# A change to a kernel

A Trainium2 kernel in Tile for eight cores. Each change is traced through the code before it is run; then its result is given, and at the end why.

## The inputs

From the reference program:

~~~python
kernel_name = 'mk_cond_resid_d1_seqx_r2_372cbf'
_drawn_inputs = setup_float32
def setup_float32(seed: int=0):
    np.random.seed(seed)
    _w = jnp.asarray
    def _rec_inputs():
        import jax
        import jax.numpy as jnp
        _rk = jax.random.key(0)
        x = -0.0003929 + 0.9999 * jax.random.normal(jax.random.fold_in(_rk, 1), (128, 128, 512), jnp.float32)
        _lenS = 128 - jax.random.randint(jax.random.fold_in(_rk, 7), (128,), 0, max(1, 128 // 4) + 1, jnp.int32)
        _lenS2 = 128 - jax.random.randint(jax.random.fold_in(_rk, 8), (128,), 0, max(1, 128 // 4) + 1, jnp.int32)
        cond_1024 = 0.00782532 + 1.00527 * jax.random.normal(jax.random.fold_in(_rk, 11), (128, 512), jnp.float32)
        return (x, cond_1024)
    x, cond_1024 = _rec_inputs()
    def _L0_cond_setup():
        import jax, jax.numpy as jnp
        import numpy as np
        EPS = 1e-08
        key = jax.random.key(0)
        ks = jax.random.split(key, 8)
        B, S, D, H = (8, 1024, 512, 512)
        scale = 1.0 / np.sqrt(D)
        return {'input_seq': jax.random.normal(ks[0], (B, S, D), dtype=jnp.float32), 'initial_hidden': jax.random.normal(ks[1], (B, H), dtype=jnp.float32), 'W_f': jax.random.normal(ks[2], (H, D), dtype=jnp.float32) * scale, 'b_f': jnp.zeros((H,), dtype=jnp.float32), 'W_i': jax.random.normal(ks[3], (H, D), dtype=jnp.float32) * scale, 'b_i': jnp.zeros((H,), dtype=jnp.float32), 'W_h': jax.random.normal(ks[4], (H, D), dtype=jnp.float32) * scale, 'b_h': jnp.zeros((H,), dtype=jnp.float32)}
    _L0_cond_all = _L0_cond_setup()
    _L0_cond_in = {k: v for k, v in _L0_cond_all.items() if k in ('W_f', 'b_f', 'W_i', 'b_i', 'W_h', 'b_h')}
    del _L0_cond_all
    return {'x': x, 'cond_1024': cond_1024, 'L0_cond_W_f': _L0_cond_in['W_f'], 'L0_cond_b_f': _L0_cond_in['b_f'], 'L0_cond_W_i': _L0_cond_in['W_i'], 'L0_cond_b_i': _L0_cond_in['b_i'], 'L0_cond_W_h': _L0_cond_in['W_h'], 'L0_cond_b_h': _L0_cond_in['b_h']}
def setup_float32(seed=0):
    import zlib
    import numpy as np
    out = dict(_drawn_inputs(seed))
    spreads = {'L0_cond_b_f': (0.0, 2.0), 'L0_cond_b_i': (0.0, 2.0), 'L0_cond_b_h': (0.0, 2.0)}
    factors = {'L0_cond_W_f': 3.734, 'L0_cond_W_i': 3.713}
    for name, (base, spread) in spreads.items():
        noise = np.random.default_rng([zlib.crc32(name.encode()), seed]).standard_normal(out[name].shape)
        drawn = base * np.exp(spread * noise) if base else spread * noise
        out[name] = jnp.asarray(drawn.astype(out[name].dtype))
    for name, factor in factors.items():
        out[name] = (out[name] * factor).astype(out[name].dtype)
    return out
def setup_inputs():
    return {k: jnp.asarray(v).astype(jnp.bfloat16) for k, v in setup_float32(0).items()}
~~~

## The kernel

This version passes the check below.

~~~python
import math
from concourse import mybir, bass, replica_groups as rg
from concourse.masks import make_identity, make_upper_triangular, make_lower_triangular
f32 = mybir.dt.float32
bf = mybir.dt.bfloat16
ALU = mybir.AluOpType
AF = mybir.ActivationFunctionType
ET = mybir.EngineType
EPS = 1e-8
K60 = 2.0 ** -60
CLAMP = 1e22
NBATCH = 16
CHUNKS = [
    [(0, 0, 256), (1, 0, 256), (0, 256, 512), (1, 256, 512)],
    [(2, 0, 512)],
    [(3, 0, 512)],
    [(4, 0, 512)],
    [(5, 0, 512)],
    [(6, 0, 512)],
    [(7, 0, 512)],
    [(8, 0, 512)],
    [(9, 0, 512)],
    [(10, 0, 512)],
    [(11, 0, 512)],
    [(12, 0, 512)],
    [(13, 0, 256)],
    [(13, 256, 512)],
    [(14, 0, 256)],
    [(14, 256, 512)],
    [(15, 0, 256)],
    [(15, 256, 384), (15, 384, 512)],
]
UNITS = [u for c in CHUNKS for u in c]
NU = len(UNITS)
NC = len(CHUNKS)
CHUNK_OF = {u: (c, i) for c, us in enumerate(CHUNKS) for i, u in enumerate(us)}
SEP = {c for c, us in enumerate(CHUNKS) if len(us) > 1 and us[0][0] == us[-1][0]}
SPLIT = list(range(NC - 5, NC))
NSEND = NC + sum(len(CHUNKS[c]) - 1 for c in SEP)
def chunk_shape(c):
    us = CHUNKS[c]
    return us[-1][0] - us[0][0] + 1, us[-1][2] - us[0][1]
ON_DVE = {('qr', 0), ('qr', 1), ('lr', 2), ('qr', 2), ('qr', 3), ('ux', 3), ('lr', 4), ('ux', 4), ('ux', 5), ('lr', 7), ('qr', 7), ('lr', 8), ('ux', 8), ('lr', 9), ('qr', 9), ('ux', 9), ('qr', 11), ('ux', 12), ('lr', 15), ('ux', 15), ('qr', 16), ('lr', 18), ('lr', 19), ('qr', 19), ('ux', 19), ('lr', 21), ('qr', 21), ('ux', 21)}
ON_POOL = {('B', 3), ('B', 4), ('V', 7), ('V', 8), ('B', 8), ('B', 9), ('V', 10), ('B', 10), ('V', 12), ('V', 14), ('V', 15), ('B', 16), ('V', 17), ('V', 18), ('V', 19), ('B', 20)}
UX_PE = [13, 14, 16, 18, 20]
OUT_ACT = [14, 16, 18, 20]
V_ACT = [1, 2, 4, 5, 6, 9, 11, 13, 20]
LEAD = [0, 1, 2, 3, 4, 5, 6, 7, 8, 9, 10, 11, 12, 13, 14, 15, 16, 17, 17, 19, 20, 21]
ORDER_HEAD = """
i.0 bias.0 f.1 exp.0 i.1 cl.0 bias.1 V.0 f.2 B.0 exp.1 i.2 E.0 cl.1 bias.2 N.0 V.1 f.3 ln.0 h.0 B.1 E.1 h.1 r.0 lr.0 q.0 i.3 N.1 exp.2 q.1 h.2 ln.1
qr.0 cl.2 h.3 q.2 V.2 lr.1 bias.3 r.1 B.2 bias.4 exp.3 qr.1 f.4 E.2 cl.3 N.2 V.3 ln.2 q.3 S3.0 B.3 i.4 ex.0 lr.2 r.2 E.3 S3.1 zu.0 exp.4 h.4 N.3 ux.0
qr.2 ln.3 cl.4 C.0 bias.5 out.0 ex.1 f.5 lr.3 q.4 r.3 V.4 zu.1 qr.3 S3.2 ux.1 C.1 i.5 ex.2 B.4 out.1 zu.2 h.5 exp.5 ux.2 E.4
"""
ORDER = """
C.2 S3.3 N.4 bias.6 ex.3 cl.5 f.6 out.2 ln.4 q.5 i.6 zu.3 V.5 lr.4 r.4 B.5 C.3 S3.4 exp.6 ux.3 qr.4 E.5 h.6 out.3 ex.4 N.5 send.0 bias.7 cl.6 f.7 ln.5
zu.4 q.6 V.6 C.4 lr.5 i.7 ux.4 r.5 B.6 out.4 h.7 qr.5 exp.7 E.6 N.6 S3.5 send.1 bias.8 cl.7 ln.6 f.8 q.7 V.7 B.7 ex.5 lr.6 i.8 E.7 r.6 zu.5 h.8 exp.8
qr.6 N.7 ux.5 S3.6 ln.7 cl.8 C.5 q.8 V.8 bias.9 ex.6 f.9 lr.7 B.8 out.5 r.7 S3.7 zu.6 send.2 i.9 ex.7 E.8 ux.6 qr.7 C.6 N.8 exp.9 h.9 zu.7 ln.8 cl.9
bias.10 ux.7 out.6 C.7 f.10 V.9 q.9 send.3 r.8 lr.8 B.9 i.10 out.7 qr.8 E.9 S3.8 exp.10 h.10 N.9 send.4 ex.8 cl.10 bias.11 V.10 q.10 f.11 ln.9 zu.8
B.10 ux.8 i.11 r.9 lr.9 qr.9 C.8 exp.11 E.10 S3.9 h.11 out.8 ex.9 N.10 send.5 bias.12 cl.11 ln.10 f.12 zu.9 q.11 V.11 lr.10 C.9 ux.9 i.12 r.10 B.11
out.9 qr.10 h.12 E.11 exp.12 N.11 send.6 S3.10 cl.12 bias.13 ln.11 q.12 f.13 V.12 B.12 ex.10 lr.11 E.12 i.13 r.11 zu.10 h.13 N.12 exp.13 ux.10 qr.11
S3.11 ln.12 cl.13 bias.14 q.13 C.10 ex.11 f.14 lr.12 out.10 V.13 zu.11 i.14 send.7 r.12 B.13 ux.11 E.13 h.14 exp.14 N.13 qr.12 C.11 cl.14 ln.13 bias.15
S3.12 out.11 V.14 f.15 q.14 ex.12 send.8 lr.13 Cx.13 B.14 i.15 r.13 E.14 h.15 exp.15 zu.12 qr.13 S3.13 N.14 bias.16 ex.13 C.12 ux.12 f.16 cl.15 out.12
ln.14 i.16 V.15 q.15 h.16 send.9 B.15 exp.16 zu.13 Cx.14 lr.14 r.14 E.15 bias.17 cl.16 C.13 N.15 qr.14 V.16 S3.14 ln.15 out.13 f.17 ex.14 lr.15 send.10
i.17 q.16 B.16 r.15 h.17 zu.14 exp.17 qr.15 S3.15 E.16 C.14 ex.15 cl.17 N.16 f.18 V.17 q.17 out.14 B.17 i.18 ln.16 zu.15 send.11 Cx.16 E.17 h.18 exp.18
ux.15 lr.16 N.17 C.15 r.16 cl.18 bias.19 ln.17 out.15 f.19 V.18 qr.16 send.12 B.18 S3.16 r.17 q.18 lr.17 i.19 E.18 ex.16 h.19 qr.17 N.18 exp.19 zu.16
S3.17 ln.18 cl.19 bias.20 C.16 q.19 V.19 f.20 ex.17 lr.18 i.20 r.18 B.19 h.20 zu.17 out.16 S3.18 qr.18 exp.20 E.19 Cx.18 C.17 ex.18 cl.20 bias.21
send.13 N.19 f.21 V.20 ux.17 q.20 i.21 ln.19 zu.18 h.21 B.20 out.17 C.18 exp.21 lr.19 r.19 send.14 out.18 E.20 S3.19 cl.21 N.20 Cx.20 send.15 V.21
ex.19 qr.19 B.21 q.21 ln.20 E.21 zu.19 r.20 lr.20 N.21 C.19 ux.19 ln.21 qr.20 S3.20 out.19 ex.20 lr.21 send.16 r.21 zu.20 S3.21 qr.21 ex.21 C.20 out.20
zu.21 pre.20 ux.21 C.21 out.21 send.17
"""
def input_shard_spec():
    ax = ("core_a", "core_b", "hbm")
    return {"x": (ax, None, None), "cond_1024": (ax, None)}
def kernel(tc, ins, outs):
    nc = tc.nc
    x, h0 = ins["x"], ins["cond_1024"]
    W = [ins["L0_cond_W_f"], ins["L0_cond_W_i"], ins["L0_cond_W_h"]]
    Bv = [ins["L0_cond_b_f"], ins["L0_cond_b_i"], ins["L0_cond_b_h"]]
    out = outs[0]
    out_r = out.rearrange("(r b) s d -> s r b d", r=8)
    pe, act, dve, pool = nc.tensor, nc.scalar, nc.vector, nc.gpsimd
    act.preload_act_table_set("natural_log_exp_and_others")
    with tc.tile_pool(name="const", bufs=1) as cp, tc.tile_pool(name="work", bufs=2) as wp, tc.tile_pool(
        name="ps", bufs=1, space=bass.MemoryType.PSUM
    ) as pp:
        recv = [cp.tile([128, 7, *chunk_shape(c)], bf, name=f"recv{c}") for c in range(NC)]
        WT = [cp.tile([128, 4, 512], bf, name=f"WT{g}") for g in range(3)]
        ident = cp.tile([128, 128], bf, name="ident")
        up = cp.tile([128, 128], bf, name="up")
        lo = cp.tile([128, 128], bf, name="lo")
        kb = cp.tile([128, 1], f32, name="kb")
        kr = cp.tile([128, 1], f32, name="kr")
        ones = cp.tile([128, 128], bf, name="ones")
        bias = cp.tile([128, 512], bf, name="bias")
        xs, qhs = {}, {}
        def load_x(b, eng=nc.sync):
            t = wp.tile([128, 512], bf, name="xt", bufs=8)
            eng.dma_start(out=t[:], in_=x[b])
            xs[b] = t
        def load_h(b):
            t = wp.tile([128, 1024], bf, name="qh", bufs=6)
            nc.sync.dma_start(out=t[:, 512:1024], in_=h0[b, :].partition_broadcast(128))
            qhs[b] = t
        T = {}
        def fi_dst(i, g):
            lead = LEAD[i]
            if g == 2:
                n = UNITS[i][0] if i < 4 else lead
                c0 = 0 if i < 4 else UNITS[lead][1]
                return T["cd", n][:, UNITS[i][1] - c0 : UNITS[i][2] - c0]
            c0 = UNITS[lead][1]
            cs = slice(UNITS[i][1] - c0, UNITS[i][2] - c0)
            return T["fi", lead][g][:, cs] if i == 2 else T["fi", lead][:, g, cs]
        def wt_(name, i, shape, dt, bufs):
            pad = [128, 2, 512] if len(shape) == 3 else [128, 512]
            T[name, i] = wp.tile(shape, dt, name=name, padded_shape=pad, bufs=bufs)
            return T[name, i]
        def x_T(b, n):
            t = cp.tile([128, 4, 128 * n], bf, name=f"xT{b}")
            for k in range(n):
                T["xT", b + k] = t[:, :, 128 * k : 128 * k + 128]
                T["xTo", b + k] = t[:].rearrange("p k s -> p (k s)")[:, 512 * k : 512 * k + 512].rearrange("p (o h) -> p o h", o=1)
            return t
        def load_xT(b):
            nc.sync.dma_start_transpose(out=x_T(b, 2)[:], in_=x[b : b + 2].rearrange("b s d -> (b s) d"))
        def e_T(b):
            tp = T["xtp", b] = pp.tile([128, 4, 128], bf, name="C", padded_shape=[128, 8, 128], bufs=2)
            for k in range(4):
                pe.transpose(tp[:, k], xs[b][:, 128 * k : 128 * k + 128], ident[:])
        def e_ev(b):
            act.copy(x_T(b, 1)[:], T["xtp", b][:])
        def e_alloc(i, gs=(0, 2)):
            if 0 in gs:
                if i == 2:
                    T["fi", i] = [pp.tile([128, 512], f32, name="C", bufs=2) for _ in range(2)]
                else:
                    T["fi", i] = pp.tile([128, 2, 512], f32, name="ps" if i in (0, 3) else "fi")
            if 2 in gs:
                T["cd", i] = pp.tile([128, 512], f32, name="cd", bufs=2)
        def bias_mm(dst, g, lo_, hi_, start, shared=False):
            pe.matmul(dst, lhsT=ones[32 * g : 32 * g + 1, :], rhs=bias[32 * g : 32 * g + 1, lo_:hi_], start=start, stop=shared or not start, skip_group_check=shared, tile_position=(32 * g, 0))
        def e_bias(i):
            b, lo_, hi_ = UNITS[i]
            if i > 3:
                hi_ = max(UNITS[j][2] for j in range(NU) if LEAD[j] == i)
                e_alloc(i)
                for g in range(2):
                    bias_mm(T["fi", i][:, g, 0 : hi_ - lo_], g, lo_, hi_, True, LEAD.count(i) > 1)
                bias_mm(T["cd", i][:, 0 : hi_ - lo_], 2, lo_, hi_, True, LEAD.count(i) > 1)
                return
            for g in range(2):
                bias_mm(fi_dst(i, g), g, lo_, hi_, False)
            if i < 2:
                e_alloc(i, (2,))
                bias_mm(T["cd", i][:], 2, 0, 512, True, True)
        def e_gate(i, g):
            b, lo_, hi_ = UNITS[i]
            first = i < 4 and g < 2
            shared = g == 2 if i < 4 else LEAD.count(LEAD[i]) > 1
            for k in range(4):
                pe.matmul(fi_dst(i, g), lhsT=T["xT", b][:, k], rhs=WT[g][:, k, lo_:hi_], start=first and k == 0, stop=not first and k == 3, skip_group_check=shared)
        def width(i):
            return UNITS[i][2] - UNITS[i][1]
        def e_exp(i):
            w = width(i)
            ac = wt_("ac", i, [128, 2, w], bf, 2)
            if i == 2:
                for g in range(2):
                    act.activation(ac[:, g], T["fi", i][g][:, 0:w], AF.Exp, scale=-1.0)
            else:
                c0 = UNITS[i][1] - UNITS[LEAD[i]][1]
                act.activation(ac[:], T["fi", LEAD[i]][:, :, c0 : c0 + w], AF.Exp, scale=-1.0)
        def e_cl(i):
            ac = T["ac", i]
            dve.tensor_scalar(ac[:], ac[:], CLAMP, None, ALU.min)
        def e_V(i):
            v = wt_("v", i, [128, width(i)], bf, 2)
            if i in V_ACT:
                act.activation(v[:], T["ac", i][:, 0], AF.Copy, bias=1.0, scale=EPS)
                return
            (pool if ("V", i) in ON_POOL else dve).tensor_scalar(v[:], T["ac", i][:, 0], EPS, 1.0, ALU.mult, ALU.add)
        def e_B(i):
            B = wt_("B", i, [128, width(i)], bf, 2)
            (pool if ("B", i) in ON_POOL else dve).tensor_tensor(B[:], T["ac", i][:, 1], T["v", i][:], ALU.mult)
        def e_E(i):
            ne = wt_("ne", i, [128, 2, width(i)], f32, 2)
            dve.scalar_tensor_tensor(ne[:, 1], T["ac", i][:, 0], 1.0, T["B", i][:], ALU.add, ALU.add)
        def e_N(i):
            ne = T["ne", i]
            dve.scalar_tensor_tensor(ne[:, 0], ne[:, 1], EPS, T["ac", i][:, 1], ALU.mult, ALU.add)
        def e_q(i):
            w = width(i)
            q = wt_("q", i, [128, w], bf, 2)
            dve.scalar_tensor_tensor(q[:], T["ac", i][:, 0], 1.0, fi_dst(i, 2), ALU.add, ALU.mult)
        def e_ln(i):
            lt = wt_("lt", i, [128, 2, width(i)], f32, 2)
            act.activation(lt[:], T["ne", i][:], AF.Ln, bias=kb[:, 0:1], scale=K60)
        def e_r(i):
            r = wt_("r", i, [128, width(i)], bf, 2)
            act.activation(r[:], T["lt", i][:, 1], AF.Exp, bias=kr[:, 0:1], scale=-1.0)
        def eng_of(name, i):
            return dve if (name, i) in ON_DVE else pool
        def e_lr(i):
            l = wt_("lr", i, [128, width(i)], bf, 2)
            eng_of("lr", i).tensor_tensor(l[:], T["lt", i][:, 0], T["lt", i][:, 1], ALU.subtract)
        def e_qr(i):
            b, lo_, hi_ = UNITS[i]
            eng_of("qr", i).tensor_tensor(qhs[b][:, lo_:hi_], T["q", i][:], T["r", i][:], ALU.mult)
        def e_S3(i):
            w = width(i)
            ps = T["ps", i] = pp.tile([128, 2, 512], f32, name="ps")
            pe.matmul(ps[:, 0, 0:w], lhsT=lo[:], rhs=T["lr", i][:], start=True, stop=True)
            pe.matmul(ps[:, 1, 0:w], lhsT=up[:], rhs=T["lr", i][:], start=True, stop=True)
        def e_ex(i):
            w = width(i)
            ex = wt_("ex", i, [128, 2, w], bf, 2)
            act.activation(ex[:], T["ps", i][:, :, 0:w], AF.Exp)
        def e_zu(i):
            b, lo_, hi_ = UNITS[i]
            t = wt_("zu", i, [128, 2, width(i)], bf, 2)
            qh = qhs[b][:].rearrange("p (t h) -> p t h", t=2)[:, :, lo_:hi_]
            dve.tensor_tensor(t[:], T["ex", i][:], qh, ALU.mult)
        def e_ux(i):
            b, lo_, hi_ = UNITS[i]
            y = wt_("ux", i, [128, width(i)], bf, 2)
            eng_of("ux", i).tensor_tensor(y[:], T["zu", i][:, 1], xs[b][:, lo_:hi_], ALU.add)
        def e_Cx(i):
            b, lo_, hi_ = UNITS[i]
            C = T["C", i] = pp.tile([128, 512], f32, name="C", bufs=2)
            pe.matmul(C[:, 0 : width(i)], lhsT=ident[:], rhs=xs[b][:, lo_:hi_], start=True, stop=False)
        def e_C(i):
            w = width(i)
            if i in UX_PE:
                C = T["C", i]
                pe.matmul(C[:, 0:w], lhsT=up[:], rhs=T["zu", i][:, 0], start=False, stop=False)
                pe.matmul(C[:, 0:w], lhsT=ident[:], rhs=T["zu", i][:, 1], start=False, stop=True)
                return
            C = T["C", i] = pp.tile([128, 512], f32, name="C", bufs=2)
            pe.matmul(C[:, 0:w], lhsT=up[:], rhs=T["zu", i][:, 0], start=True, stop=True)
        def e_out(i):
            w = width(i)
            c, k = CHUNK_OF[UNITS[i]]
            b, lo_, hi_ = UNITS[i]
            c0 = lo_ - CHUNKS[c][0][1]
            if c in SEP:
                os_[c, c0] = wp.tile([128, 1, w], bf, name=f"os{i}", bufs=1)
                dst = os_[c, c0][:, 0]
            else:
                if c not in os_ and width(i) == 512 and len(CHUNKS[c]) == 1:
                    os_[c] = T["xTo", b]
                if c not in os_:
                    os_[c] = wp.tile([128, *chunk_shape(c)], bf, name=f"ot{c}", bufs=1)
                dst = os_[c][:, b - CHUNKS[c][0][0], c0 : c0 + w]
            if i not in UX_PE:
                dve.tensor_tensor(dst, T["C", i][:, 0:w], T["ux", i][:], ALU.add)
            elif i in OUT_ACT:
                act.copy(dst, T["C", i][:, 0:w])
            else:
                dve.tensor_copy(dst, T["C", i][:, 0:w])
        os_ = {}
        tps = {}
        def load_wT(g, hf):
            nc.sync.dma_start_transpose(out=WT[g][:, :, 256 * hf : 256 * hf + 256], in_=W[g][256 * hf : 256 * hf + 256])
        def load_b(g):
            pool.dma_start(out=bias[32 * g : 32 * g + 1, :], in_=Bv[g].rearrange("(o h) -> o h", o=1))
        def dummies(n):
            for k in range(n):
                pe.matmul(warm[:, 0, 0:128], lhsT=ones[:], rhs=ones[:], start=True, stop=True)
        def e_f(i):
            if 0 < i < 4:
                e_alloc(i, (0,))
            e_gate(i, 0)
        fns = dict(T=e_T, ev=e_ev, bias=e_bias, f=e_f, i=lambda i: e_gate(i, 1), h=lambda i: e_gate(i, 2), exp=e_exp, cl=e_cl, V=e_V, B=e_B, E=e_E, N=e_N, q=e_q, ln=e_ln, r=e_r, lr=e_lr, qr=e_qr, S3=e_S3, ex=e_ex, zu=e_zu, ux=e_ux, C=e_C, Cx=e_Cx, out=e_out)
        def emit(order):
            for w in order.split():
                name, i = w.split(".")
                i = int(i)
                if name == "f" and UNITS[i][1] == 0:
                    b = UNITS[i][0]
                    if b + 4 < NBATCH and b > 3:
                        load_x(b + 4)
                    if b + 3 < NBATCH and b > 2:
                        load_h(b + 3)
                fns[name](i)
        with tc.manual_schedule(engines={ET.PE, ET.DVE, ET.Activation, ET.SP, ET.Pool}):
            load_x(0)
            load_x(1, pool)
            for hf in range(2):
                for g in range(2):
                    load_wT(g, hf)
            for hf in range(2):
                load_wT(2, hf)
            for v in "t2 h0 t4 h1 t6 t8 t10 h2 x2 t12 t14 h3 x3 h4 x4 h5 x5 x6 x7".split():
                dict(t=load_xT, h=load_h, x=load_x)[v[0]](int(v[1:]))
            make_identity(nc, ident[:])
            for g in range(3):
                load_b(g)
            make_upper_triangular(nc, up[:])
            make_lower_triangular(nc, lo[:])
            dve.memset(ones[:], 1.0)
            dve.memset(kb[:], K60)
            dve.memset(kr[:], -60.0 * math.log(2.0))
            warm = pp.tile([128, 2, 512], f32, name="fi")
            dummies(20)
            e_T(0)
            e_ev(0)
            dummies(5)
            e_alloc(0, (0,))
            e_gate(0, 0)
            e_T(1)
            e_ev(1)
            emit(ORDER_HEAD)
            pool.memset(recv[0][:, 0, 0, 0:1], 0.0)
        with tc.collective(replica_groups=[list(range(8))], shared_outs=[r[:] for r in recv], sems=NC + 1 + len(SPLIT)) as cc:
            def exchange(c, part=None):
                us = CHUNKS[c]
                h_lo, h_hi = us[0][1], us[-1][2]
                nb = chunk_shape(c)[0]
                last = c == NC - 1
                if c in SEP:
                    cs = slice(UNITS[part][1] - h_lo, UNITS[part][2] - h_lo)
                    final = UNITS[part] == us[-1]
                else:
                    cs, final = slice(0, h_hi - h_lo), True
                pieces = len(us) if c in SEP else 1
                if last:
                    u = UNITS[part] if c in SEP else (us[0][0], h_lo, h_hi)
                    o = os_[c, u[1] - h_lo] if c in SEP else os_[c]
                    act.dma_start(out=out_r[:, 0, u[0] : u[0] + nb, u[1] : u[2]], in_=o[:])
                for arm in tc.SwitchCoreId([ET.Pool, ET.SP] if final else [ET.Pool], n=128):
                    rank = arm.logical % 8
                    base = arm.logical - rank
                    dstc = rg.logical_to_physical_core_id(base, 0)
                    masks = [rg.get_dma_mask_from_physical(rg.logical_to_physical_core_id(base + r, 0), dstc) for r in range(8)]
                    sems = [cc.sems[NC + 1 + SPLIT.index(c)] if c in SPLIT and r >= 4 else cc.sems[c] for r in range(8)]
                    if rank != 0:
                        a = rg.CoreAddress.from_physical(dstc)
                        cc.remote_dma(recv[c][:, rank - 1, :, cs], os_[c, cs.start][:] if c in SEP else os_[c][:], remote_sem=sems[rank], local_sem=cc.sems[NC], pid=a.pnc, routing_id=a.rid, dma_engine_mask=masks[rank])
                        if last and final:
                            cc.wait_inc(cc.sems[NC], NSEND * bin(masks[rank]).count("1"), acquire_for_writing=[o[:] for o in os_.values()], block_collective=True)
                    elif final:
                        if c == 0:
                            cc.wait_entry_barrier(synchronizes=[])
                        b0 = us[0][0]
                        for r0, r1 in ((1, 4), (4, 8)) if c in SPLIT else ((1, 8),):
                            cc.wait_inc(sems[r0], pieces * sum(bin(m).count("1") for m in masks[r0:r1]), acquire=[recv[c][:, r0 - 1 : r1 - 1]])
                            for i in range(nb):
                                nc.sync.dma_start(out=out_r[:, r0:r1, b0 + i, h_lo:h_hi], in_=recv[c][:, r0 - 1 : r1 - 1, i])
                            if r0 == 1 and not last:
                                for u in us if c in SEP else us[:1]:
                                    hs = slice(u[1], u[2]) if c in SEP else slice(h_lo, h_hi)
                                    o = os_[c, u[1] - h_lo] if c in SEP else os_[c]
                                    nc.sync.dma_start(out=out_r[:, 0, b0 : b0 + nb, hs], in_=o[:])
            fns["send"] = lambda c: exchange(c, NU - 1)
            fns["pre"] = lambda i: exchange(CHUNK_OF[UNITS[i]][0], i)
            with tc.manual_schedule(engines={ET.PE, ET.DVE, ET.Activation, ET.Pool}):
                emit(ORDER)
~~~

## The check

Each version is built for the chip and then run in the instruction-level simulator with its race detector on. The run must end, and the outputs must be finite and agree with the reference within bounds. A version can fail by a data race, a semaphore race, a deadlock, NaN or inf, wrong values, a read of memory that it has not written, or a refusal by the build. The simulator fills memory that was never written with NaN and refuses most reads of bytes that still belong to an earlier tile. Tile gives a tile its slot at its first write; tiles of one tag take their slots in the order in which the code first writes them, while other ready work may be reordered; a deadlock over slots is found when the kernel is built. The race detector takes semaphore waits and drains, with what follows from them, as order. Queue order serves between TensorE's matmuls and transposes, except in the row-tile case below; on another engine it does not order a compute instruction's write after an earlier compute instruction's read, whatever the distance. It also counts as data races, when nothing orders them, two engines on one PSUM bank and 32-partition quadrant, reads included; two matmuls from different row tiles of one tiling mode into one bank and quadrant; and two Pool instructions in which different Q7 cores both read or both write the same 16 partitions, the cores being counted from each operand's start partition. A wait on an engine's compute instruction covers its earlier compute instructions. Most reads of SBUF or PSUM bytes last written under another tensor's name are refused, padding included.

## Change 1, to the kernel above

~~~diff
--- before.py
+++ after.py
@@ -40,33 +40,33 @@
 def chunk_shape(c):
     us = CHUNKS[c]
     return us[-1][0] - us[0][0] + 1, us[-1][2] - us[0][1]
-ON_DVE = {('qr', 0), ('qr', 1), ('lr', 2), ('qr', 2), ('qr', 3), ('ux', 3), ('lr', 4), ('ux', 4), ('ux', 5), ('lr', 7), ('qr', 7), ('lr', 8), ('ux', 8), ('lr', 9), ('qr', 9), ('ux', 9), ('qr', 11), ('ux', 12), ('lr', 15), ('ux', 15), ('qr', 16), ('lr', 18), ('lr', 19), ('qr', 19), ('ux', 19), ('lr', 21), ('qr', 21), ('ux', 21)}
-ON_POOL = {('B', 3), ('B', 4), ('V', 7), ('V', 8), ('B', 8), ('B', 9), ('V', 10), ('B', 10), ('V', 12), ('V', 14), ('V', 15), ('B', 16), ('V', 17), ('V', 18), ('V', 19), ('B', 20)}
-UX_PE = [13, 14, 16, 18, 20]
-OUT_ACT = [14, 16, 18, 20]
-V_ACT = [1, 2, 4, 5, 6, 9, 11, 13, 20]
+ON_DVE = {('qr', 0), ('ux', 0), ('lr', 1), ('qr', 1), ('ux', 1), ('lr', 2), ('ux', 2), ('lr', 4), ('qr', 4), ('ux', 4), ('ux', 5), ('lr', 6), ('ux', 6), ('qr', 7), ('lr', 8), ('qr', 9), ('qr', 10), ('ux', 11), ('ux', 13), ('lr', 14), ('qr', 14), ('qr', 16), ('qr', 18), ('lr', 19), ('lr', 20), ('lr', 21), ('qr', 21), ('ux', 21)}
+ON_POOL = {('B', 0), ('V', 1), ('V', 2), ('B', 2), ('B', 5), ('B', 6), ('V', 7), ('V', 8), ('B', 8), ('B', 9), ('B', 10), ('B', 11), ('B', 13), ('V', 14), ('B', 15), ('V', 17), ('V', 20), ('B', 20)}
+UX_PE = [12, 14, 16, 17, 18, 19, 20]
+OUT_ACT = [12, 14, 16, 18, 20]
+V_ACT = [0, 5, 9, 10, 12]
 LEAD = [0, 1, 2, 3, 4, 5, 6, 7, 8, 9, 10, 11, 12, 13, 14, 15, 16, 17, 17, 19, 20, 21]
 ORDER_HEAD = """
-i.0 bias.0 f.1 exp.0 i.1 cl.0 bias.1 V.0 f.2 B.0 exp.1 i.2 E.0 cl.1 bias.2 N.0 V.1 f.3 ln.0 h.0 B.1 E.1 h.1 r.0 lr.0 q.0 i.3 N.1 exp.2 q.1 h.2 ln.1
-qr.0 cl.2 h.3 q.2 V.2 lr.1 bias.3 r.1 B.2 bias.4 exp.3 qr.1 f.4 E.2 cl.3 N.2 V.3 ln.2 q.3 S3.0 B.3 i.4 ex.0 lr.2 r.2 E.3 S3.1 zu.0 exp.4 h.4 N.3 ux.0
-qr.2 ln.3 cl.4 C.0 bias.5 out.0 ex.1 f.5 lr.3 q.4 r.3 V.4 zu.1 qr.3 S3.2 ux.1 C.1 i.5 ex.2 B.4 out.1 zu.2 h.5 exp.5 ux.2 E.4
+i.0 bias.0 f.1 exp.0 i.1 cl.0 bias.1 V.0 f.2 exp.1 B.0 i.2 cl.1 bias.2 E.0 f.3 V.1 N.0 h.0 B.1 ln.0 E.1 h.1 q.0 r.0 lr.0 i.3 N.1 exp.2 q.1 h.2 qr.0
+ln.1 cl.2 h.3 q.2 V.2 r.1 bias.3 lr.1 B.2 bias.4 qr.1 exp.3 f.4 E.2 cl.3 N.2 V.3 S3.0 ln.2 q.3 i.4 B.3 ex.0 E.3 lr.2 r.2 h.4 zu.0 exp.4 qr.2 N.3 ux.0
+C.0 ln.3 S3.1 cl.4 bias.5 out.0 ex.1 f.5 lr.3 q.4 r.3 zu.1 qr.3 V.4 S3.2 ux.1 C.1 B.4 i.5 ex.2 out.1 E.4 S3.3 zu.2 exp.5 h.5
 """
 ORDER = """
-C.2 S3.3 N.4 bias.6 ex.3 cl.5 f.6 out.2 ln.4 q.5 i.6 zu.3 V.5 lr.4 r.4 B.5 C.3 S3.4 exp.6 ux.3 qr.4 E.5 h.6 out.3 ex.4 N.5 send.0 bias.7 cl.6 f.7 ln.5
-zu.4 q.6 V.6 C.4 lr.5 i.7 ux.4 r.5 B.6 out.4 h.7 qr.5 exp.7 E.6 N.6 S3.5 send.1 bias.8 cl.7 ln.6 f.8 q.7 V.7 B.7 ex.5 lr.6 i.8 E.7 r.6 zu.5 h.8 exp.8
-qr.6 N.7 ux.5 S3.6 ln.7 cl.8 C.5 q.8 V.8 bias.9 ex.6 f.9 lr.7 B.8 out.5 r.7 S3.7 zu.6 send.2 i.9 ex.7 E.8 ux.6 qr.7 C.6 N.8 exp.9 h.9 zu.7 ln.8 cl.9
-bias.10 ux.7 out.6 C.7 f.10 V.9 q.9 send.3 r.8 lr.8 B.9 i.10 out.7 qr.8 E.9 S3.8 exp.10 h.10 N.9 send.4 ex.8 cl.10 bias.11 V.10 q.10 f.11 ln.9 zu.8
-B.10 ux.8 i.11 r.9 lr.9 qr.9 C.8 exp.11 E.10 S3.9 h.11 out.8 ex.9 N.10 send.5 bias.12 cl.11 ln.10 f.12 zu.9 q.11 V.11 lr.10 C.9 ux.9 i.12 r.10 B.11
-out.9 qr.10 h.12 E.11 exp.12 N.11 send.6 S3.10 cl.12 bias.13 ln.11 q.12 f.13 V.12 B.12 ex.10 lr.11 E.12 i.13 r.11 zu.10 h.13 N.12 exp.13 ux.10 qr.11
-S3.11 ln.12 cl.13 bias.14 q.13 C.10 ex.11 f.14 lr.12 out.10 V.13 zu.11 i.14 send.7 r.12 B.13 ux.11 E.13 h.14 exp.14 N.13 qr.12 C.11 cl.14 ln.13 bias.15
-S3.12 out.11 V.14 f.15 q.14 ex.12 send.8 lr.13 Cx.13 B.14 i.15 r.13 E.14 h.15 exp.15 zu.12 qr.13 S3.13 N.14 bias.16 ex.13 C.12 ux.12 f.16 cl.15 out.12
-ln.14 i.16 V.15 q.15 h.16 send.9 B.15 exp.16 zu.13 Cx.14 lr.14 r.14 E.15 bias.17 cl.16 C.13 N.15 qr.14 V.16 S3.14 ln.15 out.13 f.17 ex.14 lr.15 send.10
-i.17 q.16 B.16 r.15 h.17 zu.14 exp.17 qr.15 S3.15 E.16 C.14 ex.15 cl.17 N.16 f.18 V.17 q.17 out.14 B.17 i.18 ln.16 zu.15 send.11 Cx.16 E.17 h.18 exp.18
-ux.15 lr.16 N.17 C.15 r.16 cl.18 bias.19 ln.17 out.15 f.19 V.18 qr.16 send.12 B.18 S3.16 r.17 q.18 lr.17 i.19 E.18 ex.16 h.19 qr.17 N.18 exp.19 zu.16
-S3.17 ln.18 cl.19 bias.20 C.16 q.19 V.19 f.20 ex.17 lr.18 i.20 r.18 B.19 h.20 zu.17 out.16 S3.18 qr.18 exp.20 E.19 Cx.18 C.17 ex.18 cl.20 bias.21
-send.13 N.19 f.21 V.20 ux.17 q.20 i.21 ln.19 zu.18 h.21 B.20 out.17 C.18 exp.21 lr.19 r.19 send.14 out.18 E.20 S3.19 cl.21 N.20 Cx.20 send.15 V.21
-ex.19 qr.19 B.21 q.21 ln.20 E.21 zu.19 r.20 lr.20 N.21 C.19 ux.19 ln.21 qr.20 S3.20 out.19 ex.20 lr.21 send.16 r.21 zu.20 S3.21 qr.21 ex.21 C.20 out.20
-zu.21 pre.20 ux.21 C.21 out.21 send.17
+N.4 ux.2 ex.3 cl.5 C.2 bias.6 ln.4 out.2 f.6 zu.3 q.5 ux.3 V.5 lr.4 C.3 i.6 r.4 B.5 out.3 qr.4 h.6 exp.6 send.0 E.5 S3.4 N.5 bias.7 cl.6 ex.4 f.7 q.6
+ln.5 V.6 zu.4 B.6 i.7 ux.4 r.5 h.7 lr.5 E.6 exp.7 N.6 C.4 qr.5 bias.8 cl.7 ln.6 S3.5 out.4 f.8 V.7 q.7 ex.5 send.1 B.7 i.8 lr.6 r.6 zu.5 qr.6 h.8 E.7
+exp.8 ux.5 S3.6 N.7 C.5 cl.8 ex.6 bias.9 out.5 V.8 f.9 q.8 ln.7 send.2 B.8 zu.6 i.9 r.7 ux.6 lr.7 E.8 C.6 exp.9 h.9 out.6 N.8 send.3 bias.10 cl.9 S3.7
+ln.8 qr.7 f.10 q.9 ex.7 lr.8 i.10 V.9 zu.7 r.8 S3.8 B.9 exp.10 h.10 ux.7 E.9 ex.8 bias.11 cl.10 C.7 N.9 f.11 qr.8 V.10 out.7 ln.9 B.10 i.11 q.10 zu.8
+r.9 h.11 send.4 exp.11 E.10 lr.9 qr.9 C.8 N.10 bias.12 ux.8 S3.9 cl.11 ln.10 V.11 f.12 q.11 B.11 ex.9 out.8 i.12 lr.10 r.10 E.11 h.12 zu.9 exp.12
+send.5 N.11 ux.9 C.9 qr.10 bias.13 ln.11 cl.12 S3.10 q.12 f.13 V.12 lr.11 out.9 ex.10 B.12 i.13 E.12 send.6 r.11 zu.10 h.13 qr.11 exp.13 N.12 S3.11
+ux.10 ln.12 cl.13 bias.14 V.13 q.13 C.10 f.14 ex.11 B.13 out.10 r.12 zu.11 Cx.12 send.7 i.14 lr.12 E.13 ux.11 C.11 N.13 exp.14 qr.12 h.14 out.11 ln.13
+bias.15 cl.14 send.8 S3.12 q.14 V.14 f.15 ex.12 lr.13 B.14 i.15 E.14 r.13 h.15 zu.12 exp.15 S3.13 qr.13 N.14 C.12 ex.13 cl.15 bias.16 f.16 V.15 q.15
+B.15 out.12 zu.13 i.16 ln.14 send.9 E.15 Cx.14 ux.13 C.13 h.16 N.15 exp.16 lr.14 r.14 bias.17 out.13 ln.15 S3.14 qr.14 f.17 send.10 ex.14 cl.16 lr.15
+V.16 i.17 q.16 B.16 r.15 h.17 zu.14 exp.17 qr.15 S3.15 E.16 C.14 ex.15 cl.17 N.16 f.18 V.17 q.17 out.14 zu.15 i.18 ln.16 send.11 B.17 C.15 ux.15 Cx.16
+E.17 exp.18 h.18 N.17 r.16 lr.16 bias.19 cl.18 ln.17 f.19 out.15 V.18 qr.16 send.12 S3.16 B.18 r.17 lr.17 q.18 Cx.17 i.19 ex.16 E.18 qr.17 h.19 N.18
+exp.19 zu.16 S3.17 ln.18 cl.19 bias.20 C.16 V.19 f.20 q.19 ex.17 lr.18 B.19 i.20 r.18 h.20 zu.17 out.16 S3.18 E.19 exp.20 C.17 send.13 qr.18 ex.18
+bias.21 N.19 Cx.18 f.21 out.17 ln.19 i.21 zu.18 send.14 Cx.19 cl.20 h.21 exp.21 lr.19 V.20 C.18 r.19 q.20 B.20 S3.19 cl.21 out.18 qr.19 V.21 E.20 ex.19
+Cx.20 B.21 N.20 send.15 E.21 ln.20 zu.19 N.21 r.20 C.19 lr.20 ln.21 q.21 qr.20 S3.20 out.19 ex.20 lr.21 send.16 r.21 zu.20 S3.21 qr.21 ex.21 C.20
+out.20 zu.21 pre.20 ux.21 C.21 out.21 send.17
 """
 def input_shard_spec():
     ax = ("core_a", "core_b", "hbm")
@@ -90,6 +90,8 @@
         lo = cp.tile([128, 128], bf, name="lo")
         kb = cp.tile([128, 1], f32, name="kb")
         kr = cp.tile([128, 1], f32, name="kr")
+        kb1 = cp.tile([128, 1], f32, name="kb1")
+        kb2 = cp.tile([128, 1], f32, name="kb2")
         ones = cp.tile([128, 128], bf, name="ones")
         bias = cp.tile([128, 512], bf, name="bias")
         xs, qhs = {}, {}
@@ -184,6 +186,9 @@
             (pool if ("B", i) in ON_POOL else dve).tensor_tensor(B[:], T["ac", i][:, 1], T["v", i][:], ALU.mult)
         def e_E(i):
             ne = wt_("ne", i, [128, 2, width(i)], f32, 2)
+            if ("E", i) in ON_POOL:
+                pool.tensor_tensor(ne[:, 1], T["ac", i][:, 0], T["B", i][:], ALU.add)
+                return
             dve.scalar_tensor_tensor(ne[:, 1], T["ac", i][:, 0], 1.0, T["B", i][:], ALU.add, ALU.add)
         def e_N(i):
             ne = T["ne", i]
@@ -194,6 +199,10 @@
             dve.scalar_tensor_tensor(q[:], T["ac", i][:, 0], 1.0, fi_dst(i, 2), ALU.add, ALU.mult)
         def e_ln(i):
             lt = wt_("lt", i, [128, 2, width(i)], f32, 2)
+            if ("E", i) in ON_POOL:
+                act.activation(lt[:, 1], T["ne", i][:, 1], AF.Ln, bias=kb2[:, 0:1], scale=K60)
+                act.activation(lt[:, 0], T["ne", i][:, 0], AF.Ln, bias=kb1[:, 0:1], scale=K60)
+                return
             act.activation(lt[:], T["ne", i][:], AF.Ln, bias=kb[:, 0:1], scale=K60)
         def e_r(i):
             r = wt_("r", i, [128, width(i)], bf, 2)
@@ -299,6 +308,8 @@
             make_lower_triangular(nc, lo[:])
             dve.memset(ones[:], 1.0)
             dve.memset(kb[:], K60)
+            dve.memset(kb1[:], K60 * (1.0 + EPS))
+            dve.memset(kb2[:], 2.0 * K60)
             dve.memset(kr[:], -60.0 * math.log(2.0))
             warm = pp.tile([128, 2, 512], f32, name="fi")
             dummies(20)
~~~

### Trace

1. Hunks, in order.
- `ON_DVE`, `ON_POOL`, `V_ACT`: move `lr`, `qr`, `ux`, `V`, `B` between VectorE, GpSimd and ScalarE. SBUF tags `v`, `B`, `lr`, `ux`, `qh`.
- `UX_PE` becomes [12, 14, 16, 17, 18, 19, 20], `OUT_ACT` [12, 14, 16, 18, 20]: PSUM tag `C`, fewer `ux` tiles, `Cx` for 12, 17 and 19.
- `ORDER_HEAD`, `ORDER`: new issue order; every tag, both loads, every send.
- `kb1`, `kb2`: two [128, 1] f32 tiles in `cp`.
- `e_E`, `e_ln`: a branch on `("E", i) in ON_POOL`.
- Two memsets.

2. Is the new branch reached? The new `ON_POOL` holds only 'V' and 'B' keys, so `("E", i) in ON_POOL` is false for all 22 units. E keeps `1.0 + ac + B`, and ln keeps `kb`. `kb1` and `kb2` are written and never read.

3. Space. Bytes per partition: recv 7*16*512*2 = 114688; WT 12288; ident, up, lo, ones 1024; bias 1024; xT 16384; xt 8192; qh 12288; ac 4096, v 2048, B 2048, ne 8192, q 2048, lt 8192, r 2048, lr 2048, ex 4096, zu 4096, ux 2048, together 40960; output tiles 2048 + 5*512 + 512 = 5120. The sum is 211968, and four scalar tiles at 32 B make 212096. The Trainium skill's SBUF page gives about 208 KiB usable. About 700 bytes remain; the growth is 64. Whatever else the builder reserves is not printed.

4. Does the op list match `UX_PE`? `e_C` for 12 reads `T["C", 12]`, so Cx must come first: "zu.11 Cx.12 ... C.12". Cx.14, Cx.16, Cx.17, Cx.18, Cx.19 and Cx.20 also precede their C. `ux.12`, `ux.17` and `ux.19` are gone from the order; 13, 15 and 21 keep theirs, and `e_out` reads `T["ux", i]` only for those. No missing key here.

5. PSUM tag `C`, two slots. First writes late on: C.10, Cx.12, C.11, Cx.14, C.13, C.15, Cx.16, Cx.17, Cx.18, Cx.19, Cx.20, C.21. C.11 reuses C.10's slot, and out.10 stands before it. Cx.14 needs unit 11 or 12 free: out.11 and out.12 are both earlier. C.15 follows out.13 and out.14. Cx.17 needs unit 15 gone: "out.15 ... Cx.17". Cx.18 follows out.16, Cx.19 follows out.17, Cx.20 follows out.18, C.21 follows out.19 and out.20. TensorE never waits here on something behind it.

6. Tags `fi`, `ps`, `cd`. `fi` has one slot, so a bias.i that takes it must follow the last exp that reads the previous `fi` tile: bias.5 after exp.4, bias.7 after exp.6, bias.16 after exp.15, bias.19 after exp.18, bias.21 after exp.20. `ps`: f.3 after exp.0, S3.0 after exp.3, S3.1 after ex.0, S3.3 after ex.2, S3.11 after ex.10, S3.21 after ex.20. `cd`: bias.4 after q.2, bias.5 after q.3, bias.20 after q.18, bias.21 after q.19. All hold.

7. SBUF tags with two slots: does any writer i precede a reader of i-2?
- ac: exp.2 follows N.0 and q.0; exp.12 follows N.10, q.10; exp.21 follows N.19, q.19.
- ne: E.2 after ln.0, E.11 after ln.9, E.21 after ln.19.
- q: q.2 after qr.0, q.9 after qr.7 ("ln.8 qr.7 f.10 q.9"), q.20 after qr.18.
- lt: ln.2 after r.0 and lr.0, ln.21 after r.19 and lr.19.
- lr: lr.2 after S3.0, lr.21 after S3.19.
- zu: zu.12 after C.10 and ux.10, zu.21 after C.19.
- ux: ux.13 replaces ux.10 after out.10, and ux.15 replaces ux.11 after out.11.
The order is a consistent global order for the four manual engines.

8. Producer before consumer: could `zu` read the low half of `qh` before `qr` writes it? qr.0 precedes zu.0, "qr.7 ... zu.7", "qr.10 ... zu.10", qr.21 then zu.21. Also cl.20 precedes V.20 and q.20, and N.21 precedes ln.21.

9. Output into the transposed x. `T["xTo", b]` of an even b covers flat columns 0..511 of a [4, 256] row, so it overwrites k = 0, 1 of both batches. Out of unit 14 (b 12) must therefore follow h.16 (b 13): "C.13 h.16 ... out.14". out.12 follows h.13, out.10 follows h.11. The matmuls read old x each time.

10. Loads on SP. load_x(8) at f.6 takes x[0]'s slot; ux.2 stands earlier. load_x(12) at f.10 follows ux.6, load_x(15) at f.13 follows ux.9. Later `Cx` and `ux` read batches 8 to 15, which nothing replaces.

11. load_h(b+3) takes the qh slot of b-3, freed by a later zu. In the old order each such zu precedes the next send. Now f.8 (h 9, freed by zu.5) has send.1 between, f.9 has send.2 before zu.6, and f.13 has send.6 before zu.10. Can SP stick? The send's Switch covers Pool and, on its final piece, SP. zu.5 is on VectorE; it needs ex.5 and qr.5, both issued before send.1, and the VectorE work in between (B.7, lr.6) needs V.7 and ln.6, also earlier. Even if the load stays ahead of the Switch on SP, VectorE does not wait for SP, so execution has no cycle. SP is outside the second `manual_schedule`, so the load may also move behind the Switch. The one open point is whether the builder's slot search may pass a Switch; the printed lines do not show it.

12. Do the sends still match? send.0 follows out.3, send.1 out.4, send.9 out.12, send.13 out.16, send.16 out.19, then pre.20 after out.20 and send.17 last. That is 18 + 1 pieces, equal to `NSEND` = 19. Past the entry barrier, other ranks wait for local sends only, so rank 0's later SP work stalls nobody.

13. Operand legality. Of the order's compute ops GpSimd gets only `V`, `B`, `lr`, `qr`, `ux`, all in SBUF; every PSUM read (`q`, `out`, `exp`, `ex`, `ev`) stays on VectorE or ScalarE. All pool operands start at partition 0, so a Q7 core meets only its own 16 partitions. Bias matmuls keep row tile 0 in fi bank 0, 32 in bank 1, 64 in cd. out.17 and out.19 use `dve.tensor_copy` from PSUM to bf16 SBUF, which is allowed. Adding x through `ident` accumulates in fp32, so values move only by rounding.

14. Weighing: nothing certain was found. The riskiest new access is the qh load crossing a send (step 11), closed as far as the lines go by zu.5 depending only on work before send.1; a build-time slot deadlock is the leading alternative. Next is the tight SBUF total. The forecast is a pass.

Verdict before the run: it passes the check (chance of passing: 73 in 100).

### Result

The version passed the check.

## Why change 1 passed

A near version was refused by the build:

~~~text
ValueError: I-1188: Engine Pool is invalid for TensorScalarPtr instruction. Must be DVE. A scalar_tensor_tensor runs only on the Vector engine (DVE), and the compiler refuses the program. Use nc.vector.scalar_tensor_tensor
~~~

From that version to this one (the hunks that bear on the fault; 3 others are left out):

~~~diff
--- before.py
+++ after.py
@@ -41,31 +41,31 @@
     us = CHUNKS[c]
     return us[-1][0] - us[0][0] + 1, us[-1][2] - us[0][1]
-ON_DVE = {('qr', 0), ('qr', 1), ('lr', 2), ('qr', 2), ('qr', 3), ('ux', 3), ('lr', 4), ('ux', 4), ('ux', 5), ('lr', 7), ('qr', 7), ('lr', 8), ('ux', 8), ('lr', 9), ('qr', 9), ('ux', 9), ('qr', 11), ('ux', 12), ('lr', 15), ('ux', 15), ('qr', 16), ('lr', 18), ('lr', 19), ('qr', 19), ('ux', 19), ('lr', 21), ('qr', 21), ('ux', 21)}
-ON_POOL = {('E', 8), ('N', 9), ('E', 16), ('N', 18), ('B', 3), ('B', 4), ('V', 7), ('V', 8), ('B', 8), ('B', 9), ('V', 10), ('B', 10), ('V', 12), ('V', 14), ('V', 15), ('B', 16), ('V', 17), ('V', 18), ('V', 19), ('B', 20)}
-UX_PE = [13, 14, 16, 18, 20]
-OUT_ACT = [14, 16, 18, 20]
-V_ACT = [1, 2, 4, 5, 6, 9, 11, 13, 20]
+ON_DVE = {('qr', 0), ('ux', 0), ('lr', 1), ('qr', 1), ('ux', 1), ('lr', 2), ('ux', 2), ('lr', 4), ('qr', 4), ('ux', 4), ('ux', 5), ('lr', 6), ('ux', 6), ('qr', 7), ('lr', 8), ('qr', 9), ('qr', 10), ('ux', 11), ('ux', 13), ('lr', 14), ('qr', 14), ('qr', 16), ('qr', 18), ('lr', 19), ('lr', 20), ('lr', 21), ('qr', 21), ('ux', 21)}
+ON_POOL = {('B', 0), ('V', 1), ('V', 2), ('B', 2), ('B', 5), ('B', 6), ('V', 7), ('V', 8), ('B', 8), ('B', 9), ('B', 10), ('B', 11), ('B', 13), ('V', 14), ('B', 15), ('V', 17), ('V', 20), ('B', 20)}
+UX_PE = [12, 14, 16, 17, 18, 19, 20]
+OUT_ACT = [12, 14, 16, 18, 20]
+V_ACT = [0, 5, 9, 10, 12]
 LEAD = [0, 1, 2, 3, 4, 5, 6, 7, 8, 9, 10, 11, 12, 13, 14, 15, 16, 17, 17, 19, 20, 21]
 ORDER_HEAD = """
-i.0 bias.0 f.1 exp.0 i.1 cl.0 bias.1 V.0 f.2 B.0 exp.1 i.2 E.0 cl.1 bias.2 N.0 V.1 f.3 ln.0 h.0 B.1 E.1 h.1 r.0 lr.0 q.0 i.3 N.1 exp.2 q.1 h.2 ln.1
-qr.0 cl.2 h.3 q.2 V.2 lr.1 bias.3 r.1 B.2 bias.4 exp.3 qr.1 f.4 E.2 cl.3 N.2 V.3 ln.2 q.3 S3.0 B.3 i.4 ex.0 lr.2 r.2 E.3 S3.1 zu.0 exp.4 h.4 N.3 ux.0
-qr.2 ln.3 cl.4 C.0 bias.5 out.0 ex.1 f.5 lr.3 q.4 r.3 V.4 zu.1 qr.3 S3.2 ux.1 C.1 i.5 ex.2 B.4 out.1 zu.2 h.5 exp.5 ux.2 E.4
+i.0 bias.0 f.1 exp.0 i.1 cl.0 bias.1 V.0 f.2 exp.1 B.0 i.2 cl.1 bias.2 E.0 f.3 V.1 N.0 h.0 B.1 ln.0 E.1 h.1 q.0 r.0 lr.0 i.3 N.1 exp.2 q.1 h.2 qr.0
+ln.1 cl.2 h.3 q.2 V.2 r.1 bias.3 lr.1 B.2 bias.4 qr.1 exp.3 f.4 E.2 cl.3 N.2 V.3 S3.0 ln.2 q.3 i.4 B.3 ex.0 E.3 lr.2 r.2 h.4 zu.0 exp.4 qr.2 N.3 ux.0
+C.0 ln.3 S3.1 cl.4 bias.5 out.0 ex.1 f.5 lr.3 q.4 r.3 zu.1 qr.3 V.4 S3.2 ux.1 C.1 B.4 i.5 ex.2 out.1 E.4 S3.3 zu.2 exp.5 h.5
 """
 ORDER = """
-C.2 S3.3 N.4 bias.6 ex.3 cl.5 f.6 out.2 ln.4 q.5 i.6 zu.3 V.5 lr.4 r.4 B.5 C.3 S3.4 exp.6 ux.3 qr.4 E.5 h.6 out.3 ex.4 N.5 send.0 bias.7 cl.6 f.7 ln.5
-zu.4 q.6 V.6 C.4 lr.5 i.7 ux.4 r.5 B.6 out.4 h.7 qr.5 exp.7 E.6 N.6 S3.5 send.1 bias.8 cl.7 ln.6 f.8 q.7 V.7 B.7 ex.5 lr.6 i.8 E.7 r.6 zu.5 h.8 exp.8
-qr.6 N.7 ux.5 S3.6 ln.7 cl.8 C.5 q.8 V.8 bias.9 ex.6 f.9 lr.7 B.8 out.5 r.7 S3.7 zu.6 send.2 i.9 ex.7 E.8 ux.6 qr.7 C.6 N.8 exp.9 h.9 zu.7 ln.8 cl.9
-bias.10 ux.7 out.6 C.7 f.10 V.9 q.9 send.3 r.8 lr.8 B.9 i.10 out.7 qr.8 E.9 S3.8 exp.10 h.10 N.9 send.4 ex.8 cl.10 bias.11 V.10 q.10 f.11 ln.9 zu.8
-B.10 ux.8 i.11 r.9 lr.9 qr.9 C.8 exp.11 E.10 S3.9 h.11 out.8 ex.9 N.10 send.5 bias.12 cl.11 ln.10 f.12 zu.9 q.11 V.11 lr.10 C.9 ux.9 i.12 r.10 B.11
-out.9 qr.10 h.12 E.11 exp.12 N.11 send.6 S3.10 cl.12 bias.13 ln.11 q.12 f.13 V.12 B.12 ex.10 lr.11 E.12 i.13 r.11 zu.10 h.13 N.12 exp.13 ux.10 qr.11
-S3.11 ln.12 cl.13 bias.14 q.13 C.10 ex.11 f.14 lr.12 out.10 V.13 zu.11 i.14 send.7 r.12 B.13 ux.11 E.13 h.14 exp.14 N.13 qr.12 C.11 cl.14 ln.13 bias.15
-S3.12 out.11 V.14 f.15 q.14 ex.12 send.8 lr.13 Cx.13 B.14 i.15 r.13 E.14 h.15 exp.15 zu.12 qr.13 S3.13 N.14 bias.16 ex.13 C.12 ux.12 f.16 cl.15 out.12
-ln.14 i.16 V.15 q.15 h.16 send.9 B.15 exp.16 zu.13 Cx.14 lr.14 r.14 E.15 bias.17 cl.16 C.13 N.15 qr.14 V.16 S3.14 ln.15 out.13 f.17 ex.14 lr.15 send.10
-i.17 q.16 B.16 r.15 h.17 zu.14 exp.17 qr.15 S3.15 E.16 C.14 ex.15 cl.17 N.16 f.18 V.17 q.17 out.14 B.17 i.18 ln.16 zu.15 send.11 Cx.16 E.17 h.18 exp.18
-ux.15 lr.16 N.17 C.15 r.16 cl.18 bias.19 ln.17 out.15 f.19 V.18 qr.16 send.12 B.18 S3.16 r.17 q.18 lr.17 i.19 E.18 ex.16 h.19 qr.17 N.18 exp.19 zu.16
-S3.17 ln.18 cl.19 bias.20 C.16 q.19 V.19 f.20 ex.17 lr.18 i.20 r.18 B.19 h.20 zu.17 out.16 S3.18 qr.18 exp.20 E.19 Cx.18 C.17 ex.18 cl.20 bias.21
-send.13 N.19 f.21 V.20 ux.17 q.20 i.21 ln.19 zu.18 h.21 B.20 out.17 C.18 exp.21 lr.19 r.19 send.14 out.18 E.20 S3.19 cl.21 N.20 Cx.20 send.15 V.21
-ex.19 qr.19 B.21 q.21 ln.20 E.21 zu.19 r.20 lr.20 N.21 C.19 ux.19 ln.21 qr.20 S3.20 out.19 ex.20 lr.21 send.16 r.21 zu.20 S3.21 qr.21 ex.21 C.20 out.20
-zu.21 pre.20 ux.21 C.21 out.21 send.17
+N.4 ux.2 ex.3 cl.5 C.2 bias.6 ln.4 out.2 f.6 zu.3 q.5 ux.3 V.5 lr.4 C.3 i.6 r.4 B.5 out.3 qr.4 h.6 exp.6 send.0 E.5 S3.4 N.5 bias.7 cl.6 ex.4 f.7 q.6
+ln.5 V.6 zu.4 B.6 i.7 ux.4 r.5 h.7 lr.5 E.6 exp.7 N.6 C.4 qr.5 bias.8 cl.7 ln.6 S3.5 out.4 f.8 V.7 q.7 ex.5 send.1 B.7 i.8 lr.6 r.6 zu.5 qr.6 h.8 E.7
+exp.8 ux.5 S3.6 N.7 C.5 cl.8 ex.6 bias.9 out.5 V.8 f.9 q.8 ln.7 send.2 B.8 zu.6 i.9 r.7 ux.6 lr.7 E.8 C.6 exp.9 h.9 out.6 N.8 send.3 bias.10 cl.9 S3.7
+ln.8 qr.7 f.10 q.9 ex.7 lr.8 i.10 V.9 zu.7 r.8 S3.8 B.9 exp.10 h.10 ux.7 E.9 ex.8 bias.11 cl.10 C.7 N.9 f.11 qr.8 V.10 out.7 ln.9 B.10 i.11 q.10 zu.8
+r.9 h.11 send.4 exp.11 E.10 lr.9 qr.9 C.8 N.10 bias.12 ux.8 S3.9 cl.11 ln.10 V.11 f.12 q.11 B.11 ex.9 out.8 i.12 lr.10 r.10 E.11 h.12 zu.9 exp.12
+send.5 N.11 ux.9 C.9 qr.10 bias.13 ln.11 cl.12 S3.10 q.12 f.13 V.12 lr.11 out.9 ex.10 B.12 i.13 E.12 send.6 r.11 zu.10 h.13 qr.11 exp.13 N.12 S3.11
+ux.10 ln.12 cl.13 bias.14 V.13 q.13 C.10 f.14 ex.11 B.13 out.10 r.12 zu.11 Cx.12 send.7 i.14 lr.12 E.13 ux.11 C.11 N.13 exp.14 qr.12 h.14 out.11 ln.13
+bias.15 cl.14 send.8 S3.12 q.14 V.14 f.15 ex.12 lr.13 B.14 i.15 E.14 r.13 h.15 zu.12 exp.15 S3.13 qr.13 N.14 C.12 ex.13 cl.15 bias.16 f.16 V.15 q.15
+B.15 out.12 zu.13 i.16 ln.14 send.9 E.15 Cx.14 ux.13 C.13 h.16 N.15 exp.16 lr.14 r.14 bias.17 out.13 ln.15 S3.14 qr.14 f.17 send.10 ex.14 cl.16 lr.15
+V.16 i.17 q.16 B.16 r.15 h.17 zu.14 exp.17 qr.15 S3.15 E.16 C.14 ex.15 cl.17 N.16 f.18 V.17 q.17 out.14 zu.15 i.18 ln.16 send.11 B.17 C.15 ux.15 Cx.16
+E.17 exp.18 h.18 N.17 r.16 lr.16 bias.19 cl.18 ln.17 f.19 out.15 V.18 qr.16 send.12 S3.16 B.18 r.17 lr.17 q.18 Cx.17 i.19 ex.16 E.18 qr.17 h.19 N.18
+exp.19 zu.16 S3.17 ln.18 cl.19 bias.20 C.16 V.19 f.20 q.19 ex.17 lr.18 B.19 i.20 r.18 h.20 zu.17 out.16 S3.18 E.19 exp.20 C.17 send.13 qr.18 ex.18
+bias.21 N.19 Cx.18 f.21 out.17 ln.19 i.21 zu.18 send.14 Cx.19 cl.20 h.21 exp.21 lr.19 V.20 C.18 r.19 q.20 B.20 S3.19 cl.21 out.18 qr.19 V.21 E.20 ex.19
+Cx.20 B.21 N.20 send.15 E.21 ln.20 zu.19 N.21 r.20 C.19 lr.20 ln.21 q.21 qr.20 S3.20 out.19 ex.20 lr.21 send.16 r.21 zu.20 S3.21 qr.21 ex.21 C.20
+out.20 zu.21 pre.20 ux.21 C.21 out.21 send.17
 """
 def input_shard_spec():
@@ -185,8 +187,11 @@
         def e_E(i):
             ne = wt_("ne", i, [128, 2, width(i)], f32, 2)
-            (pool if ("E", i) in ON_POOL else dve).scalar_tensor_tensor(ne[:, 1], T["ac", i][:, 0], 1.0, T["B", i][:], ALU.add, ALU.add)
+            if ("E", i) in ON_POOL:
+                pool.tensor_tensor(ne[:, 1], T["ac", i][:, 0], T["B", i][:], ALU.add)
+                return
+            dve.scalar_tensor_tensor(ne[:, 1], T["ac", i][:, 0], 1.0, T["B", i][:], ALU.add, ALU.add)
         def e_N(i):
             ne = T["ne", i]
-            (pool if ("N", i) in ON_POOL else dve).scalar_tensor_tensor(ne[:, 0], ne[:, 1], EPS, T["ac", i][:, 1], ALU.mult, ALU.add)
+            dve.scalar_tensor_tensor(ne[:, 0], ne[:, 1], EPS, T["ac", i][:, 1], ALU.mult, ALU.add)
         def e_q(i):
             w = width(i)
~~~

What broke the near version was the engine of E and N. The near version's `ON_POOL` held `('E', 8)`, `('N', 9)`, `('E', 16)` and `('N', 18)`, and its lines `(pool if ("E", i) in ON_POOL else dve).scalar_tensor_tensor(...)`, with the same form for N, sent those four units to GpSimd. The message names that pairing: "Engine Pool is invalid for TensorScalarPtr instruction. Must be DVE."

The deciding rule, that a scalar_tensor_tensor runs only on VectorE, comes from the message.

Here N is plainly `dve.scalar_tensor_tensor(ne[:, 0], ...)`. E reaches `dve.scalar_tensor_tensor(ne[:, 1], ...)` unless its key is in `ON_POOL`. The new set holds only V and B keys, so the branch with `pool.tensor_tensor` and its `e_ln` partner are never taken, and `kb1` and `kb2` are written but unread. Even a taken E branch would issue a different instruction, a two-input add; that path was not run.

The kernel before the change was protected the same way: E and N were written on `dve` directly. The reordering is the other risk. Each reuse of a `C`, `fi`, `ps` or `cd` slot comes after the old tile's last reader, for example "out.15" before "Cx.17" and "out.11" before "Cx.14".

On a chip. No chip run of this version is shown, and a pass in the simulator leaves that open.

The trace in hindsight. The forecast was right; steps 2 and 13 decided the engine question, steps 5 to 7 the slots.

Step 4: "13, 15 and 21 keep theirs" is false for 13. The old `UX_PE` held 13 and the old order had Cx.13, so ux.13 is new. Its "only for those" also leaves out units 0 to 11, whose `e_out` reads `T["ux", i]` too.

Step 11: "VectorE does not wait for SP" is false. `zu` and `ux` read tiles that SP loads; zu.5 itself needs only h0[3], loaded at the start.

Step 13: "keep row tile 0 in fi bank 0" is not general. Units 0 and 3 use `ps`, unit 2 two `C` tiles.

The byte sum, 212096, recounts. The pass settles the space doubt and step 11's slot search, which rested on unprinted builder behaviour. Step 7 sampled its tags; `v`, `B`, `r` and `ex` went unlisted.

To carry over. When a change moves elementwise work between engines through sets of keys, check which keys each set really holds and which instruction each key then issues on GpSimd: by the message, scalar_tensor_tensor is refused there. Where the issue order changes too, check each reused slot's last reader against its next first write.
